# A change to a kernel

A Trainium2 kernel in Tile for eight cores. Each change is traced through the code before it is run; then its result is given, and at the end why.

## The inputs

From the reference program:

~~~python
kernel_name = 'mk_adaln_d2_jaxref_r8_508d01'
~~~

The reference program's inputs, by name, type and shape, before any split over the cores:

~~~text
L0_attn_x: bfloat16 [32, 256, 128]
L0_attn_Wq: bfloat16 [128, 128]
L0_attn_bq: bfloat16 [128]
L0_attn_Wk: bfloat16 [128, 128]
L0_attn_bk: bfloat16 [128]
L0_attn_Wv: bfloat16 [128, 128]
L0_attn_bv: bfloat16 [128]
L0_attn_Wo: bfloat16 [128, 128]
L0_attn_bo: bfloat16 [128]
L0_attn_slopes: bfloat16 [16]
L0_ffn_router_weight: bfloat16 [128, 16]
L0_ffn_gate_up_proj: bfloat16 [16, 128, 128]
L0_ffn_gate_up_proj_bias: bfloat16 [16, 128]
L0_ffn_down_proj: bfloat16 [16, 64, 128]
L0_ffn_down_proj_bias: bfloat16 [16, 128]
L0_c: bfloat16 [32, 128]
L0_wmod: bfloat16 [128, 768]
L1_attn_W_query: bfloat16 [16, 128, 8]
L1_attn_W_key: bfloat16 [16, 128, 8]
L1_attn_W_val: bfloat16 [16, 128, 8]
L1_attn_W_out: bfloat16 [16, 8, 128]
L1_ffn_router_w: bfloat16 [16, 128]
L1_ffn_Wg: bfloat16 [16, 128, 64]
L1_ffn_Wu: bfloat16 [16, 128, 64]
L1_ffn_Wd: bfloat16 [16, 64, 128]
L1_ffn_Sg: bfloat16 [128, 256]
L1_ffn_Su: bfloat16 [128, 256]
L1_ffn_Sd: bfloat16 [256, 128]
L1_ffn_shared_gate_w: bfloat16 [128, 1]
L1_c: bfloat16 [32, 128]
L1_wmod: bfloat16 [128, 768]
~~~

## The kernel

This version passes the check below.

~~~python
import functools
import math
from contextlib import ExitStack
import numpy as np
import concourse.bass as bass
from concourse import mybir
from concourse.kernels.custom_comms.operand import DstId, remote_transfer
from concourse.libnrt import (
    PhysicalAddress,
    get_dma_mask_from_physical,
    logical_to_physical_core_id,
)
AF = mybir.ActivationFunctionType
ALU = mybir.AluOpType
F32 = mybir.dt.float32
BF = mybir.dt.bfloat16
HF = mybir.dt.float16
RSQ8 = 1.0 / math.sqrt(8.0)
CORES = ("core_a", "core_b", "hbm")
PEF = 0.85
GLIM = 7.0 * 1.702 / (1.0 + math.exp(-7.0 * 1.702))
def input_shard_spec():
    return {
        "L0_attn_x": (CORES, None, None),
        "L0_c": (CORES, None),
        "L1_c": (CORES, None),
    }
@functools.cache
def _route(logical, node_parity):
    rank = logical % 8
    ps = logical_to_physical_core_id(logical, node_parity, trn_type="TRN2")
    pd = logical_to_physical_core_id(logical - rank, node_parity, trn_type="TRN2")
    return rank, PhysicalAddress.from_phys(pd), get_dma_mask_from_physical(ps, pd)
def kernel(tc, ins, outs):
    with ExitStack() as es:
        _body(tc, ins, outs[0], es)
def _body(tc, ins, out, es):
    nc = tc.nc
    V, S, G, T = nc.vector, nc.scalar, nc.gpsimd, nc.tensor
    cst = es.enter_context(tc.sbuf_pool(name="cst", bufs=1))
    wk = es.enter_context(tc.sbuf_pool(name="wk", bufs=2))
    psc = es.enter_context(tc.psum_pool(name="psc", bufs=2))
    pcp = es.enter_context(tc.psum_pool(name="pc", bufs=1))
    pfp = es.enter_context(tc.psum_pool(name="pf", bufs=3))
    drp = es.enter_context(tc.tile_pool(name="dr", bufs=2, space=bass.MemoryType.DRAM))
    def c_tile(shape, dt, name):
        return cst.tile(shape, dt, name=name)
    es.enter_context(tc.manual_schedule(engines={
        mybir.EngineType.PE, mybir.EngineType.DVE, mybir.EngineType.Pool, mybir.EngineType.Activation}))
    def load(dst, src, eng=None):
        (eng or nc.sync).dma_start(out=dst, in_=src)
    x0 = c_tile([128, 8, 128], BF, "x0")
    xr = ins["L0_attn_x"].rearrange("b (p t) d -> p b (t d)", t=2)
    arrive = {}
    def first(key, dst, src):
        load(dst, src)
        arrive[key] = 3.0 + .38 * len(arrive)
    cT = c_tile([128, 2, 4], BF, "cT")
    wm = [c_tile([128, 768], BF, f"wm{l}") for l in range(2)]
    wqkvo = c_tile([128, 4, 128], BF, "wqkvo")
    bq = c_tile([128, 1], BF, "bq")
    bcol = c_tile([128, 1], BF, "bcol")
    bo = c_tile([1, 128], BF, "bo")
    slp = c_tile([128, 16], BF, "slp")
    def first_x(b):
        first(f"x{b}", x0[:, 2 * b:2 * b + 2, :].rearrange("p t d -> p (t d)"), xr[:, b])
    first("c0", cT[:, 0], ins["L0_c"].rearrange("b d -> d b"))
    first_x(0)
    first("Wq", wqkvo[:, 0, :], ins["L0_attn_Wq"][:, :])
    first("wm0", wm[0][:], ins["L0_wmod"][:, :])
    first("Wk", wqkvo[:, 1, :], ins["L0_attn_Wk"][:, :])
    first("bq", bq[:], ins["L0_attn_bq"][:].unsqueeze(1))
    first("Wv", wqkvo[:, 2, :], ins["L0_attn_Wv"][:, :])
    first("slp", slp[:], ins["L0_attn_slopes"][:].partition_broadcast(128))
    first_x(1)
    first_x(2)
    first("Wo", wqkvo[:, 3, :], ins["L0_attn_Wo"][:, :])
    first("bv", bcol[:], ins["L0_attn_bv"][:].unsqueeze(1))
    first("bo", bo[:], ins["L0_attn_bo"][:].unsqueeze(0))
    first_x(3)
    first("c1", cT[:, 1], ins["L1_c"].rearrange("b d -> d b"))
    first("wm1", wm[1][:], ins["L1_wmod"][:, :])
    rwb = [c_tile([128, 16], BF, "rwb0"), c_tile([128, 1], BF, "rwb1")]
    rw = [c_tile([128, 16], F32, "rw0"), c_tile([128, 17], F32, "rw1")]
    load(rwb[0][:], ins["L0_ffn_router_weight"][:, :])
    gu0 = c_tile([128, 16, 128], BF, "gu0")
    load(gu0[:], ins["L0_ffn_gate_up_proj"].rearrange("e d f -> d e f"))
    gbr = c_tile([128, 16, 64], BF, "gbr")
    ubr = c_tile([128, 16, 64], BF, "ubr")
    gub = ins["L0_ffn_gate_up_proj_bias"].rearrange("e (f t) -> t (e f)", t=2)
    wd = [c_tile([128, 8, 128], BF, "wd0"), c_tile([128, 10, 128], BF, "wd1")]
    load(wd[0][:], ins["L0_ffn_down_proj"].rearrange("(c e) f d -> (e f) c d", e=2))
    db = c_tile([128, 128], BF, "db")
    w1 = c_tile([128, 3, 16, 8], BF, "w1")
    for i, n in enumerate(("query", "key", "val")):
        load(w1[:, i], ins["L1_attn_W_" + n].rearrange("h d k -> d h k"))
    w1o = c_tile([128, 128], BF, "w1o")
    load(w1o[:], ins["L1_attn_W_out"].rearrange("h v e -> (h v) e"))
    rw1r = c_tile([16, 128], BF, "rw1r")
    load(rw1r[:], ins["L1_ffn_router_w"][:, :])
    load(rwb[1][:], ins["L1_ffn_shared_gate_w"][:, :])
    wg1 = c_tile([128, 1280], BF, "wg1")
    wu1 = c_tile([128, 1280], BF, "wu1")
    for t, e, s in ((wg1, "Wg", "Sg"), (wu1, "Wu", "Su")):
        load(t[:, 0:1024].rearrange("p (e f) -> p e f", e=16), ins["L1_ffn_" + e].rearrange("e d f -> d e f"))
        load(t[:, 1024:1280], ins["L1_ffn_" + s][:, :])
    load(wd[1][:, 0:8], ins["L1_ffn_Wd"].rearrange("(c e) f d -> (e f) c d", e=2))
    load(wd[1][:, 8:10], ins["L1_ffn_Sd"].rearrange("(c p) d -> p c d", p=128))
    identf = c_tile([128, 128], F32, "identf")
    identh = c_tile([128, 128], HF, "identh")
    identb = c_tile([128, 128], BF, "identb")
    mhalf = c_tile([128, 1], F32, "mhalf")
    hmask = c_tile([128, 4], F32, "hmask")
    kpi = c_tile([128, 2], mybir.dt.int32, "kpi")
    ones2 = c_tile([128, 256], BF, "ones2")
    kp = c_tile([128, 2], F32, "kp")
    vx = [[c_tile([128, 2, 16, 10], BF if l == 0 else HF, f"vx{l}{b}") for b in range(4)] for l in range(2)]
    ev = [c_tile([128, 7, 256 * n], BF, f"ev{k}") for k, n in enumerate((2, 1, 1))]
    x1 = [c_tile([128, 8, 128], F32, f"x1_{l}") for l in range(2)]
    x2 = [c_tile([128, 8, 128], F32, "x2"), c_tile([128, 8, 128], BF, "y")]
    xin = [x0, x2[0]]
    now = [0.0]
    free = {"V": 0.0, "G": 0.0, "T": 0.0, "S": 0.0}
    psum_free = [0.0, 0.0, 0.0]
    ready_list = []
    LAT = 0.1
    class Task:
        def __init__(self, fn, eng, cost, deps=(), prio=0, al=False, fr=False, gcost=0.0, lat=0.0):
            self.fn, self.eng, self.cost, self.deps, self.prio = fn, eng, cost * (PEF if eng == "T" else 1.0), [x for x in deps if x is not None], prio
            self.al, self.fr, self.gcost, self.lat, self.end = al, fr, gcost, lat, None
            ready_list.append(self)
        def ok(self):
            t = now[0]
            for x in self.deps:
                if x.end is None or x.end + (x.lat if x.eng == self.eng else max(x.lat, LAT)) > t + 1e-9:
                    return False
            return not self.al or min(psum_free) <= t
        def emit(self, eng=None):
            eng = eng or self.eng
            cost = self.gcost if (self.eng in "XN" and eng == "G") else self.cost
            if self.al:
                psum_free[psum_free.index(min(psum_free))] = 1e9
            self.fn(eng) if self.eng in "XN" else self.fn()
            self.end = max(now[0], free[eng]) + cost
            free[eng] = self.end
            if self.fr:
                psum_free[psum_free.index(1e9)] = self.end + LAT
            if self in ready_list:
                ready_list.remove(self)
    def pick(eng):
        if free[eng] > now[0] + 1e-9:
            return
        own = [x for x in ready_list if (x.eng == eng or (eng == "V" and x.eng == "N")) and x.ok()]
        if own:
            return min(own, key=lambda x: x.prio).emit(eng)
        if eng in "VG":
            both = [x for x in ready_list if x.eng == "X" and x.ok()]
            if eng == "G":
                ahead = [x.prio for x in ready_list if x.eng in "VN" and x.ok()]
                both += [x for x in ready_list if x.eng == "N" and x.ok() and sum(p < x.prio for p in ahead) >= 3]
            if both:
                min(both, key=lambda x: x.prio).emit(eng)
    def engine(e):
        return V if e == "V" else G
    def ln_tasks(src, t0, l, k, dst, dep, prio):
        box = {}
        def stats():
            sv = wk.tile([128, 2, 6], F32, name="st", bufs=4)
            mv = box["mv"] = wk.tile([128, 2, 2], F32, name="mv", bufs=4)
            for t in range(2):
                V.bn_stats(sv[:, t, :], src[:, t0 + t, :])
            for t in range(2):
                V.bn_aggr(mv[:, t, :], sv[:, t, :])
        def rstd():
            rs = box["rs"] = wk.tile([128, 2], F32, name="rs", bufs=4)
            G.tensor_scalar(rs[:], box["mv"][:, :, 1], 1e-5, None, ALU.add)
            G.tensor_tensor(rs[:], rs[:], mhalf[:, 0:1].to_broadcast([128, 2]), ALU.pow)
        def norm(e):
            xn = box["xn"] = wk.tile([128, 2, 128], F32 if k else HF, name=f"xn{k}", bufs=3)
            for t in range(2):
                engine(e).tensor_scalar(xn[:, t, :], src[:, t0 + t, :], box["mv"][:, t, 0:1], box["rs"][:, t:t + 1],
                                        ALU.subtract, ALU.mult)
        def tr():
            box["pm"] = pfp.tile([128, 2, 128], F32 if k else HF, name="m_ln", tag="f")
            for t in range(2):
                T.transpose(box["pm"][:, t, :], box["xn"][:, t, :], (identf if k else identh)[:])
        def ev_():
            bb = t0 // 2
            V.tensor_scalar(dst[:], box["pm"][:].rearrange("p t d -> p (t d)"),
                            modc[l][:, k + 1, bb:bb + 1], modc[l][:, k, bb:bb + 1], ALU.mult, ALU.add)
        x = Task(stats, "V", .7, [dep], prio)
        x = Task(rstd, "G", .95, [x, marks["idn"]], prio - .5)
        x = Task(norm, "N", .5, [x], prio, gcost=1.55)
        x = Task(tr, "T", .34 if k else .22, [x, marks["idn"]], prio, al=True)
        return Task(ev_, "V", .34, [x, marks["modc"][l]], prio, fr=True)
    qk = {}
    def pre_tasks(l, b, dep, prio):
        hT = wk.tile([128, 256], HF, name="hT1", bufs=3)
        qm = wk.tile([128, 4, 256], HF, name="qm", bufs=4)
        kT = wk.tile([128, 256], HF, name="kT", bufs=4)
        box = {}
        x = ln_tasks(xin[l], 2 * b, l, 0, hT, dep, prio)
        def qkm():
            pm = box["qk"] = pfp.tile([128, 2, 256], F32, name="m_qk", tag="f")
            T.matmul(pm[:, 0, :], lhsT=wqT[l], rhs=hT[:], start=True, stop=True)
            T.matmul(pm[:, 1, :], lhsT=wkT[l], rhs=hT[:], start=True, stop=True)
        def qke():
            q = box["q"] = wk.tile([128, 256], HF, name="q", bufs=3)
            if l == 0:
                V.tensor_scalar(q[:], box["qk"][:, 0, :], bqf[:], None, ALU.add)
            else:
                V.tensor_copy(q[:], box["qk"][:, 0, :])
        def kke():
            V.tensor_copy(kT[:], box["qk"][:, 1, :])
        def kv():
            pm = box["kv"] = pfp.tile([128, 256], F32, name="m_v", tag="f")
            for kt in range(2):
                T.matmul(pm[:, 128 * kt:128 + 128 * kt], lhsT=hT[:, 128 * kt:128 * kt + 128], rhs=wvT[l], start=True, stop=True)
        def kve():
            pm = box["kv"]
            dst = vx[l][b][:].rearrange("p k h c -> p (k h) c")[:, :, 0:8]
            src = pm[:].rearrange("p (kh d) -> p kh d", d=8)
            if l == 0 and not exact[0]:
                V.tensor_tensor(dst, src, eb[:].rearrange("p k h -> p (k h)").unsqueeze(2).to_broadcast([128, 32, 8]), ALU.mult)
            else:
                V.tensor_copy(dst, src)
        def fin(half):
            for i in (2 * half, 2 * half + 1):
                V.tensor_scalar(qm[:, i, :], box["q"][:], hmask[:, i:i + 1], None, ALU.mult)
        h = x
        x = Task(qkm, "T", .45, [x] + marks["wqk"][l], prio, al=True)
        y = Task(qke, "V", .4, [x], prio)
        y = Task(kke, "V", .34, [y], prio, fr=True)
        y = Task(lambda: fin(0), "V", .4, [y], prio)
        f1 = Task(lambda: fin(1), "V", .4, [y], prio)
        z = Task(kv, "T", .25, [h] + marks["wv"][l], prio, al=True)
        z = Task(kve, "V", .34, [z], prio, fr=True)
        qk[l, b] = (qm, kT, y, f1, z)
    ctxs = {}
    class Unit:
        def __init__(self, mm, act, mm_cost, act_cost, table, after=None):
            self.mm, self.act, self.mc, self.ac, self.table, self.after = mm, act, mm_cost * PEF, act_cost, table, after
    exact = [False]
    zs = [c_tile([128, 4, 32, 2], F32, f"zs{l}") for l in range(2)]
    zc = c_tile([128, 4, 32, 2], F32, "zc")
    zok = c_tile([128, 2], F32, "zok")
    zbf = c_tile([128, 2], BF, "zbf")
    zall = c_tile([128, 8, 2], BF, "zall")
    zmin = c_tile([128, 1], BF, "zmin")
    zint = c_tile([1, 1], mybir.dt.int32, "zint")
    kcol = c_tile([128, 2, 128], F32, "kcol")
    kci = c_tile([128, 2, 128], mybir.dt.int32, "kci")
    sl8 = c_tile([128, 16], F32, "sl8")
    def range_tasks(l):
        lo, hi = ((2.0 ** -40, 2.0 ** 60), (2.0 ** -60, 2.0 ** 100))[l]
        def rng():
            V.tensor_scalar(zc[:], zs[l][:], lo, hi, ALU.max, ALU.min)
            V.tensor_tensor(zc[:], zc[:], zs[l][:], ALU.is_equal)
            V.tensor_reduce(zok[:, l:l + 1], zc[:].rearrange("p b h c -> p (b h c)"), mybir.AxisListType.X, ALU.min)
            if l == 1:
                V.tensor_copy(zbf[:], zok[:])
        Task(rng, "V", .8, [last_cn[0]], 34.5)
    def units_e(l, b):
        qm, kT, _, _, _ = qk[l, b]
        out = []
        for u in range(8):
            i, jp = u // 2, u % 2
            box = {}
            def mm(i=i, jp=jp, box=box):
                s = box["s"] = psc.tile([128, 2, 2, 256], F32, name="s", tag="sc")
                for kt in range(2):
                    for jj in range(2):
                        j = 2 * jp + jj
                        T.matmul(s[:, jj, kt, :], lhsT=kT[32 * j:32 * j + 32, 128 * kt:128 * kt + 128],
                                 rhs=qm[32 * j:32 * j + 32, i, :], start=True, stop=True, tile_position=(32 * j, 0))
            def act(box=box):
                p = box["p"] = wk.tile([128, 2, 2, 256], BF, name="p", bufs=5)
                S.activation(p[:], box["s"][:], AF.Exp, scale=RSQ8)
            def act_exact(i=i, jp=jp, box=box):
                s = psc.tile([128, 2, 2, 256], F32, name="s", tag="sc")
                for jj in range(2):
                    j = 2 * jp + jj
                    for qt in range(2):
                        T.matmul(s[:, jj, qt, :], lhsT=qm[32 * j:32 * j + 32, i, 128 * qt:128 * qt + 128],
                                 rhs=kT[32 * j:32 * j + 32, :], start=True, stop=True, tile_position=(32 * j, 0))
                st, mx = xst, xmx
                for jj in range(2):
                    h = 4 * (2 * jp + jj) + i
                    for qt in range(2):
                        if l == 0:
                            V.scalar_tensor_tensor(st[:, jj, qt, :], kcol[:].rearrange("p t k -> p (t k)"), sl8[:, h:h + 1], s[:, jj, qt, :], ALU.mult, ALU.add)
                        else:
                            V.tensor_copy(st[:, jj, qt, :], s[:, jj, qt, :])
                V.tensor_reduce(mx[:], st[:].rearrange("p j q k -> p (j q) k"), mybir.AxisListType.X, ALU.max)
                V.tensor_tensor(st[:].rearrange("p j q k -> p (j q) k"), st[:].rearrange("p j q k -> p (j q) k"),
                                mx[:].unsqueeze(2).to_broadcast([128, 4, 256]), ALU.subtract)
                pq = xpq
                S.activation(pq[:], st[:], AF.Exp, scale=RSQ8)
                pt = psc.tile([128, 2, 2, 256], HF, name="s", tag="sc")
                for jj in range(2):
                    for kt in range(2):
                        for qt in range(2):
                            T.transpose(pt[:, jj, kt, 128 * qt:128 * qt + 128], pq[:, jj, qt, 128 * kt:128 * kt + 128], identh[:])
                p = box["p"] = wk.tile([128, 2, 2, 256], BF, name="p", bufs=5)
                V.tensor_copy(p[:], pt[:])
            def pv(i=i, jp=jp, box=box, u=u):
                if u == 0:
                    ctxs[l, b] = pcp.tile([128, 2, 16, 10], F32, name="ctx")
                ctx, p = ctxs[l, b], box["p"]
                for jj in range(2):
                    h = 4 * (2 * jp + jj) + i
                    for qt in range(2):
                        for kt in range(2):
                            T.matmul(ctx[:, qt, h, :], lhsT=p[:, jj, kt, 128 * qt:128 * qt + 128], rhs=vx[l][b][:, kt, h, :],
                                     start=(kt == 0), stop=(kt == 1))
            def after(exp, pv=pv, u=u):
                deps = [exp, qk[l, b][4], last_cn[0] if u == 0 else None]
                x = Task(pv, "T", .2, deps, -900)
                if u == 7:
                    chain(l, b, x)
            if exact[0]:
                mm, act = (lambda: None), act_exact
            out.append(Unit(mm, act, .43, .91, 0, after))
        return out
    last_cn = [None]
    cns = []
    def chain(l, b, pv):
        prio = PRIO[l, b]
        box = {}
        def norm():
            ctx = ctxs[l, b]
            rz = wk.tile([128, 2, 16], F32, name="rz")
            if not exact[0]:
                V.tensor_copy(zs[l][:, b], ctx[:, :, :, 8:10].rearrange("p q h c -> p (q h) c"))
            V.reciprocal(rz[:], ctx[:, :, :, 8])
            cn = box["cn"] = wk.tile([128, 2, 128], HF, name="cn")
            V.tensor_tensor(cn[:].rearrange("p q (h d) -> p (q h) d", h=16), ctx[:].rearrange("p q h c -> p (q h) c")[:, :, 0:8],
                            rz[:].rearrange("p q h -> p (q h)").unsqueeze(2).to_broadcast([128, 32, 8]), ALU.mult)
        def tr():
            box["pm"] = pfp.tile([128, 2, 128], HF, name="m_ct", tag="f")
            for qt in range(2):
                T.transpose(box["pm"][:, qt, :], box["cn"][:, qt, :], identh[:])
        def ce():
            box["cT"] = wk.tile([128, 2, 128], HF, name="cT_")
            V.tensor_copy(box["cT"][:], box["pm"][:])
        def wo():
            pm = box["pm"] = pfp.tile([128, 2, 128], F32, name="m_o", tag="f")
            for qt in range(2):
                T.matmul(pm[:, qt, :], lhsT=box["cT"][:, qt, :], rhs=wog[l][:, b, :], start=True, stop=(l == 1))
                if l == 0:
                    T.matmul(pm[:, qt, :], lhsT=ones2[:, 0:128], rhs=bob[:, b, :], start=False, stop=True)
        def res():
            V.tensor_tensor(x1[l][:, 2 * b:2 * b + 2, :], box["pm"][:], xin[l][:, 2 * b:2 * b + 2, :], ALU.add)
        x = last_cn[0] = Task(norm, "V", .75, [pv], -900)
        cns.append(x)
        if len(cns) in (4, 8) and not exact[0]:
            range_tasks(l)
        x = Task(tr, "T", .25, [x], prio, al=True)
        x = Task(ce, "V", .2, [x], prio, fr=True)
        x = Task(wo, "T", .26, [x, marks["wo", l]], prio, al=True)
        x = Task(res, "V", .34, [x], prio, fr=True)
        route_tasks(l, b, x, prio)
    ff = {}
    def route_tasks(l, b, dep, prio):
        nr = 16 if l == 0 else 17
        hF = wk.tile([128, 256], F32, name="hF", bufs=2)
        hT = wk.tile([128, 256], HF, name="hT2", bufs=4)
        f = ff[l, b] = dict(hT=hT)
        box = {}
        x = ln_tasks(x1[l], 2 * b, l, 2, hF, dep, prio)
        def cast(e):
            engine(e).tensor_copy(hT[:], hF[:])
        f["h"] = Task(cast, "N", .2, [x], prio, gcost=.3)
        def rmm():
            pm = box["pm"] = pfp.tile([128, 2, 17], F32, name="m_r", tag="f")
            for t in range(2):
                T.matmul(pm[:, t, 0:nr], lhsT=hF[:, 128 * t:128 * t + 128], rhs=rw[l][:], start=True, stop=True)
        def top2():
            pm = box["pm"]
            m8 = wk.tile([128, 2, 8], F32, name="m8")
            for t in range(2):
                V.max(m8[:, t, :], pm[:, t, 0:16])
            mask = box["mask"] = wk.tile([128, 2, 17], F32, name="mask", bufs=4)
            ms = wk.tile([128, 2, 1], F32, name="ms")
            V.tensor_tensor(ms[:], m8[:, :, 0:1], m8[:, :, 1:2], ALU.add)
            V.tensor_tensor(mask[:, :, 0:16], pm[:, :, 0:16], m8[:, :, 1:2].to_broadcast([128, 2, 16]), ALU.is_ge)
            d = box["d"] = wk.tile([128, 2, 17], F32, name="d")
            V.scalar_tensor_tensor(d[:, :, 0:16], ms[:].to_broadcast([128, 2, 16]), -0.5, pm[:, :, 0:16], ALU.mult, ALU.add)
            if l == 1:
                V.memset(mask[:, :, 16:17], 1.0)
                V.tensor_scalar(d[:, :, 16:17], pm[:, :, 16:17], 0.5, None, ALU.mult)
        def tanh():
            tt = box["tt"] = wk.tile([128, 2, 17], F32, name="tt")
            S.activation(tt[:, :, 0:nr], box["d"][:, :, 0:nr], AF.Tanh)
        def w2():
            w = box["w"] = wk.tile([128, 2, 17], HF, name="w2")
            V.scalar_tensor_tensor(w[:, :, 0:nr], box["tt"][:, :, 0:nr], 1.0, box["mask"][:, :, 0:nr], ALU.add, ALU.mult)
        def wtr():
            box["pm"] = pfp.tile([17, 2, 128], HF, name="m_wT", tag="f")
            for t in range(2):
                T.transpose(box["pm"][0:nr, t, :], box["w"][:, t, 0:nr], identh[:])
        def wout():
            wT = f["wT"] = wTs[b]
            V.tensor_scalar(wT[0:nr, :], box["pm"][0:nr].rearrange("p t q -> p (t q)"), 0.5, None, ALU.mult)
            wdr = drp.tile([17, 256], HF, name="wdr", bufs=4)
            wb = f["wb"] = wk.tile([128, 9, 256], HF, name="wb", bufs=4)
            load(wdr[0:nr, :], wT[0:nr, :])
            for e in range(2):
                load(wb[64 * e:64 * e + 64, 0:8, :], wdr[e:16:2, :].partition_broadcast(64))
            if l == 1:
                load(wb[:, 8, :], wdr[16, :].partition_broadcast(128))
        x = Task(rmm, "T", .2, [x, marks["rw", l]], prio, al=True)
        x = Task(top2, "V", .7, [x], prio, fr=True)
        x = f["tanh"] = Task(tanh, "S", .2, [x], prio)
        x = Task(w2, "V", .15, [x], prio)
        x = Task(wtr, "T", .2, [x], prio, al=True)
        f["w"] = Task(wout, "V", .2, [x], prio, fr=True, lat=6.2)
    def units_s(l, b):
        nch = 8 if l == 0 else 10
        f = ff[l, b]
        hT = f["hT"]
        f["sg"] = wk.tile([128, 10, 256], HF, name="sg", bufs=4)
        sg = f["sg"]
        f["sunits"] = {}
        out = []
        for c0 in range(0, nch, 4):
            n = min(4, nch - c0)
            box = {}
            def mm(c0=c0, n=n, box=box):
                s = box["s"] = psc.tile([128, 4, 256], F32, name="sgp", tag="sc")
                for k in range(n):
                    c = c0 + k
                    if l == 0:
                        wgt = gu0[:].rearrange("p e (f t) -> p e f t", t=2)[:, 2 * c:2 * c + 2, :, 0]
                        T.matmul(s[:, k, :], lhsT=wgt, rhs=hT[:], start=True, stop=False)
                        T.matmul(s[:, k, :], lhsT=gbr[:, 2 * c:2 * c + 2, :].rearrange("p e f -> p (e f)"), rhs=ones2[:, 0:256], start=False, stop=True)
                    else:
                        T.matmul(s[:, k, :], lhsT=wg1[:, 128 * c:128 * c + 128], rhs=hT[:], start=True, stop=True)
            def act(c0=c0, n=n, box=box):
                S.activation(sg[:, c0:c0 + n, :], box["s"][:, 0:n, :], AF.Silu, scale=(1.702 if l == 0 else 1.0))
            def after(x, c0=c0, n=n):
                for c in range(c0, c0 + n):
                    f["sunits"][c] = x
                if c0 + n == nch:
                    up_tasks(l, b)
            out.append(Unit(mm, act, n * .18 * (2 if l == 0 else 1), .06 + .213 * n, 18, after))
        return out
    def up_tasks(l, b):
        prio = PRIO[l, b]
        nst = 4 if l == 0 else 5
        f = ff[l, b]
        hT, sg = f["hT"], f["sg"]
        act = wk.tile([128, 10, 256], HF, name="act", bufs=3)
        us, gws, ucs, gls = {}, {}, {}, {}
        def glin(k):
            gls[k] = wk.tile([128, 2, 256], HF, name="gl", bufs=3)
            V.tensor_scalar(gls[k][:], sg[:, 2 * k:2 * k + 2, :], GLIM, 1.0 / 1.702, ALU.min, ALU.mult)
        def gate_w(k, e):
            wb = f["wb"]
            cs = slice(2 * k, 2 * k + 2)
            gws[k] = wk.tile([128, 2, 256], HF, name="gw", bufs=6)
            wbs = wb[:, cs, :] if k < 4 else wb[:, 8:9, :].to_broadcast([128, 2, 256])
            engine(e).tensor_tensor(gws[k][:], gls[k][:] if l == 0 else sg[:, cs, :], wbs, ALU.mult)
        def u_mm(k):
            u = us[k] = pfp.tile([128, 2, 256], F32, name="u", tag="f")
            for i in range(2):
                c = 2 * k + i
                if l == 0:
                    wup = gu0[:].rearrange("p e (f t) -> p e f t", t=2)[:, 2 * c:2 * c + 2, :, 1]
                    T.matmul(u[:, i, :], lhsT=wup, rhs=hT[:], start=True, stop=False)
                    T.matmul(u[:, i, :], lhsT=ubr[:, 2 * c:2 * c + 2, :].rearrange("p e f -> p (e f)"), rhs=ones2[:, 0:256], start=False, stop=True)
                else:
                    T.matmul(u[:, i, :], lhsT=wu1[:, 128 * c:128 * c + 128], rhs=hT[:], start=True, stop=True)
        def clip(k):
            ucs[k] = wk.tile([128, 2, 256], HF, name="uc", bufs=4)
            V.tensor_scalar(ucs[k][:], us[k][:], -6.0, 8.0, ALU.max, ALU.min)
        def prod(k):
            V.tensor_tensor(act[:, 2 * k:2 * k + 2, :], us[k][:] if l else ucs[k][:], gws[k][:], ALU.mult)
        ps, cl = [], []
        for k in range(nst):
            su = f["sunits"][2 * k + 1]
            pk = prio + .01 * k
            g = Task(functools.partial(glin, k), "V", .21, [f["w"], su, ps[k - 3] if k >= 3 else None], pk) if l == 0 else None
            g = Task(functools.partial(gate_w, k), "X", .34, [g, f["w"], su], pk, gcost=1.11)
            u = Task(functools.partial(u_mm, k), "T", .78 if l == 0 else .4, [f["w"], f["h"]] + ([ps[k - 2]] if k >= 2 else []) + ([g] if l == 1 else []), pk + .02, al=True)
            if l == 0:
                u = Task(functools.partial(clip, k), "V", .6, [u], pk, fr=True)
                ps.append(Task(functools.partial(prod, k), "V", .34, [u, g], pk))
            else:
                ps.append(Task(functools.partial(prod, k), "V", .61, [u, g], pk, fr=True))
        box = {}
        nch = 2 * nst
        def down(t):
            if t == 0:
                box["pm"] = pfp.tile([128, 2, 128], F32, name="m_d", tag="f")
            pm = box["pm"]
            for c in range(nch):
                T.matmul(pm[:, t, :], lhsT=act[:, c, 128 * t:128 * t + 128], rhs=wd[l][:, c, :], start=(c == 0), stop=(l == 1 and c == nch - 1))
            if l == 0:
                T.matmul(pm[:, t, :], lhsT=f["wT"][:, 128 * t:128 * t + 128], rhs=db[:], start=False, stop=True)
        def dmul():
            tmp = box["tmp"] = wk.tile([128, 2, 128], F32, name="tmp")
            V.tensor_tensor(tmp[:], box["pm"][:], gbs[l][:, b:b + 1, :].to_broadcast([128, 2, 128]), ALU.mult)
        def dadd(e):
            engine(e).tensor_tensor(x2[l][:, 2 * b:2 * b + 2, :], box["tmp"][:], x1[l][:, 2 * b:2 * b + 2, :], ALU.add)
        x = Task(lambda: down(0), "T", .086 * (nch + 1), ps[-3:], prio, al=True)
        x = Task(lambda: down(1), "T", .086 * (nch + 1), [x], prio)
        x = Task(dmul, "V", .34, [x], prio, fr=True)
        x = Task(dadd, "N", .34, [x], prio, gcost=.65)
        if l == 0:
            pre_tasks(1, b, x, prio)
    PRIO = {(l, b): 10 * (4 * l + b) for l in range(2) for b in range(4)}
    PRIO[1, 3] = 35
    class Arrival:
        eng, lat = "Q", 0.0
        def __init__(self, key):
            self.end = arrive[key]
    arrive["rw"] = 20.0
    dma = {k: Arrival(k) for k in arrive}
    def ident():
        G.memset(mhalf[:], -0.5)
        G.memset(identf[:], 1.0)
        G.affine_select(out=identf[:], in_=identf[:], compare_op=ALU.is_equal, fill=0.0, base=0, pattern=[[-1, 128]], channel_multiplier=1)
        G.tensor_copy(identh[:], identf[:])
        G.tensor_copy(identb[:], identf[:])
    def iota():
        G.iota(kpi[:], pattern=[[1, 2]], base=0, channel_multiplier=2)
    def hm():
        V.reduce_sum(hmask[:], identf[:].rearrange("p (j i r) -> p i j r", j=4, i=4), axis=mybir.AxisListType.XY)
        V.memset(ones2[:], 1.0)
    idn = Task(ident, "G", 1.0, [], -990)
    iot = Task(iota, "G", .1, [], -980)
    hmt = Task(hm, "V", .5, [idn], -700)
    modc = [c_tile([128, 4, 4], F32, f"modc{l}") for l in range(2)]
    wog = [c_tile([128, 4, 128], HF, f"wog{l}") for l in range(2)]
    gbs = [c_tile([128, 4, 128], F32, f"gbs{l}") for l in range(2)]
    gaps = [c_tile([4, 256], HF, f"gr_{l}") for l in range(2)]
    sel = c_tile([4, 4, 128], BF, "sel")
    bob = c_tile([128, 4, 128], HF, "bob")
    br = c_tile([1, 128], F32, "br")
    wTs = [c_tile([128, 256], HF, f"wT{b}") for b in range(4)]
    sps = [c_tile([128, 2, 4], BF, f"sp{l}") for l in range(2)]
    wt0 = c_tile([128, 4, 128], BF, "wt0")
    bqf = c_tile([128, 1], F32, "bqf")
    slm = c_tile([128, 16], F32, "slm")
    eb = c_tile([128, 2, 16], F32, "eb")
    wqT = [wt0[:, 0, :], w1[:, 0].rearrange("p h k -> p (h k)")]
    wkT = [wt0[:, 1, :], w1[:, 1].rearrange("p h k -> p (h k)")]
    wvT = [wt0[:, 2, :], w1[:, 2].rearrange("p h k -> p (h k)")]
    woT = [wt0[:, 3, :], w1o[:]]
    def silu_c(l, dep, prio):
        ch = c_tile([128, 4], F32, f"ch{l}")
        th = c_tile([128, 4], F32, f"th{l}")
        sc_ = c_tile([128, 4], F32, f"sc_{l}")
        def split():
            V.scalar_tensor_tensor(sc_[:], th[:], 1.0, ch[:], ALU.add, ALU.mult)
            V.tensor_copy(sps[l][:, 0, :], sc_[:])
            V.tensor_tensor(sps[l][:, 1, :], sc_[:], sps[l][:, 0, :], ALU.subtract)
        x = Task(lambda: V.tensor_scalar(ch[:], cT[:, l], 0.5, None, ALU.mult), "V", .1, [dep], prio)
        x = Task(lambda: S.activation(th[:], ch[:], AF.Tanh), "S", .15, [x], prio)
        return Task(split, "V", .35, [x], prio)
    def mod_cols(l, deps, prio):
        box = {}
        def mm():
            pm = box["pm"] = pfp.tile([128, 4, 4], F32, name="m_mod", tag="f")
            for k, i in enumerate((0, 1, 3, 4)):
                for h in range(2):
                    T.matmul(pm[:, k, :], lhsT=wm[l][:, 128 * i:128 * i + 128], rhs=sps[l][:, h, :], start=(h == 0), stop=(h == 1))
        def evac():
            V.tensor_copy(modc[l][:, 0::2, :], box["pm"][:, 0::2, :])
            V.tensor_scalar(modc[l][:, 1::2, :], box["pm"][:, 1::2, :], 1.0, None, ALU.add)
        x = Task(mm, "T", .3, deps, prio, al=True)
        return Task(evac, "V", .2, [x], prio, fr=True)
    def mod_rows(l, deps, prio):
        box = {}
        s2 = c_tile([4, 256], F32, f"s2_{l}")
        ag = c_tile([4, 256], F32, f"ag_{l}")
        def mm():
            pm = box["pm"] = pfp.tile([4, 2, 128], F32, name="m_g", tag="f")
            for k, i in enumerate((2, 5)):
                for h in range(2):
                    T.matmul(pm[:, k, :], lhsT=sps[l][:, h, :], rhs=wm[l][:, 128 * i:128 * i + 128], start=(h == 0), stop=(h == 1))
        def clamp():
            pmf = box["pm"][:].rearrange("p a b -> p (a b)")
            V.tensor_scalar(s2[:], pmf, 0.0, 0.5, ALU.is_ge, ALU.subtract)
            V.scalar_tensor_tensor(ag[:], s2[:], 4.0, pmf, ALU.mult, ALU.mult)
        def clamp2():
            V.scalar_tensor_tensor(gaps[l][:], ag[:], 0.5, s2[:], ALU.max, ALU.mult)
        x = Task(mm, "T", .5, deps, prio, al=True)
        x = Task(clamp, "V", .75, [x], prio, fr=True)
        return Task(clamp2, "V", .34, [x], prio)
    def fold(l, half, deps, prio):
        bs = slice(2 * half, 2 * half + 2)
        box = {}
        def mm():
            ps = box["ps"] = pfp.tile([128, 2, 256], F32, name="gbc", tag="f")
            for b in range(2):
                T.matmul(ps[:, b, :], lhsT=sel[:, 2 * half + b, :], rhs=gaps[l][:], start=True, stop=True)
        def wo_():
            V.tensor_tensor(wog[l][:, bs], box["ps"][:, :, 0:128], woT[l].unsqueeze(1).to_broadcast([128, 2, 128]), ALU.mult)
        def bo_():
            V.tensor_tensor(bob[0:1, bs], box["ps"][0:1, :, 0:128], br[:].unsqueeze(1).to_broadcast([1, 2, 128]), ALU.mult)
        def gb_():
            V.tensor_copy(gbs[l][:, bs], box["ps"][:, :, 128:256])
        x = Task(mm, "T", .47, deps, prio, al=True)
        x = Task(wo_, "V", .34, [x], prio)
        if l == 0:
            x = Task(bo_, "V", .34, [x], prio)
        Task(gb_, "V", .34, [x], prio, fr=True)
        return x
    def tr_w(lo, hi, deps, prio):
        box = {}
        def mm():
            pm = box["pm"] = pfp.tile([128, hi - lo, 128], BF, name="m_wt", tag="f")
            for i in range(lo, hi):
                T.transpose(pm[:, i - lo, :], wqkvo[:, i, :], identb[:])
        x = Task(mm, "T", .11 * (hi - lo), [idn] + deps, prio, al=True)
        return Task(lambda: V.tensor_copy(wt0[:, lo:hi], box["pm"][:]), "V", .07 + .07 * (hi - lo), [x], prio, fr=True)
    def alibi():
        V.tensor_scalar(slm[:], slp[:], 255.0, 0.0, ALU.mult, ALU.max)
        V.tensor_copy(kp[:], kpi[:])
        V.tensor_copy(bqf[:], bq[:])
        for kt in range(2):
            V.scalar_tensor_tensor(eb[:, kt, :], slp[:], kp[:, kt:kt + 1], slm[:], ALU.mult, ALU.subtract)
    def bo_row():
        box = {}
        def mm():
            pm = box["pm"] = pfp.tile([1, 128], F32, name="m_bo", tag="f")
            T.matmul(pm[:], lhsT=bcol[:], rhs=woT[0], start=True, stop=False)
            T.matmul(pm[:], lhsT=ones2[0:1, 0:1], rhs=bo[:], start=False, stop=True)
        x = Task(mm, "T", .35, [wot, dma["bv"], dma["bo"], hmt], 1.2, al=True)
        return Task(lambda: V.tensor_copy(br[:], box["pm"][:]), "V", .2, [x], 1.2, fr=True)
    def rw_t(prio):
        box = {}
        def mm():
            box["pm"] = pfp.tile([128, 16], BF, name="m_rw", tag="f")
            T.transpose(box["pm"][:], rw1r[:], identb[0:16, 0:16])
        def evac():
            V.tensor_copy(rw[1][:, 0:16], box["pm"][:])
            V.tensor_copy(rw[1][:, 16:17], rwb[1][:])
        x = Task(mm, "T", .15, [idn, dma["rw"]], prio, al=True)
        return Task(evac, "V", .15, [x], prio, fr=True)
    def vones(l, b):
        if l == 0:
            G.tensor_copy(vx[0][b][:, :, :, 8:9], eb[:].unsqueeze(3))
            G.memset(vx[0][b][:, :, :, 9:10], 1.0)
        else:
            G.memset(vx[1][b][:, :, :, 8:10], 1.0)
    def sel_copy():
        G.tensor_copy(sel[:], identf[0:4, 0:4].unsqueeze(2).to_broadcast([4, 4, 128]))
        G.memset(bob[:], 0.0)
    x = silu_c(0, dma["c0"], -950)
    mc0 = mod_cols(0, [x, dma["wm0"]], -950)
    wqkt = tr_w(0, 2, [dma["Wq"], dma["Wk"]], -900)
    wvt = tr_w(2, 3, [dma["Wv"]], -880)
    x = Task(alibi, "V", .5, [dma["slp"], dma["bq"], iot], -890)
    ebt = Task(lambda: S.activation(eb[:], eb[:], AF.Exp), "S", .15, [x], -890)
    marks = {"modc": {0: mc0, 1: None}, "wqk": {0: [wqkt, hmt, x], 1: []}, "wv": {0: [wvt, ebt], 1: []}, "idn": idn}
    for b in range(4):
        Task(functools.partial(vones, 0, b), "G", .3, [ebt], -850 if b == 0 else 1)
        pre_tasks(0, b, dma[f"x{b}"], -880 if b == 0 else b)
    selt = Task(sel_copy, "G", 1.0, [idn], .5)
    wot = tr_w(3, 4, [dma["Wo"]], 1.2)
    br_ = bo_row()
    x = mod_rows(0, [mc0], 1.2)
    x = fold(0, 0, [x, selt, br_], 1.2)
    marks["wo", 0] = fold(0, 1, [x], 1.2)
    marks["rw", 0] = Task(lambda: V.tensor_copy(rw[0][:], rwb[0][:]), "V", .1, [dma["rw"]], 4)
    def pads(b):
        if b == 0:
            G.memset(gbr[:].bitcast(F32), 0.0)
            load(gbr[0:1].rearrange("p e f -> p (e f)"), gub[0:1, :])
        elif b == 1:
            G.memset(ubr[:].bitcast(F32), 0.0)
            G.memset(ubr[0:2], 1.0)
            load(ubr[0:1].rearrange("p e f -> p (e f)"), gub[1:2, :])
        elif b == 2:
            G.memset(db[:], 0.0)
            load(db[0:16, :], ins["L0_ffn_down_proj_bias"][:, :])
    for b in range(3):
        Task(functools.partial(pads, b), "G", (.5, 1.4, .2)[b], [], 1.5)
    for b in range(4):
        Task(functools.partial(G.memset, wTs[b][:], 0.0), "G", .3, [], 2)
    def layer1(dep):
        x = silu_c(1, dep, 4)
        Task(functools.partial(vones, 1, 0), "G", .2, [dep], 5)
        x = marks["modc"][1] = mod_cols(1, [x], 4)
        x = mod_rows(1, [x], 4)
        x = fold(1, 0, [x], 4)
        marks["wo", 1] = fold(1, 1, [x], 4)
        marks["rw", 1] = rw_t(4)
    layer1(qk[0, 3][4])
    for b in range(1, 4):
        Task(functools.partial(vones, 1, b), "G", .2, [], 5)
    for e in ev:
        ef = e[:].bitcast(F32)
        for r in range(7):
            Task(functools.partial(G.memset, ef[:, r, :], 0.0), "G", .22, [], 99)
    outr = out.rearrange("(r b) (p t) d -> p r b (t d)", r=8, t=2)
    def send(cc, ev, k, b0, nb, s0=0):
        src = x2[1][:, 2 * b0:2 * b0 + 2 * nb, :].rearrange("p t d -> p (t d)")
        for arm in tc.SwitchCoreId([mybir.EngineType.Pool], n=256):
            rank, pa0, mask = _route(arm.logical, arm.node_id_4 & 1)
            if rank == 0:
                cc.wait_inc(cc.sems[s0 + k], 7 * 8, acquire=[ev[k][:]])
            else:
                eng = [e for e in range(16) if mask >> e & 1][:8]
                cc.remote_dma_fused([remote_transfer(
                    dst_ids=[DstId(rid=pa0.rid, pnc=pa0.pnc)], dma_engine_mask=sum(1 << e for e in eng),
                    remote_sem=cc.sems[s0 + k].sem, src=src, dst=ev[k][:, rank - 1, :])])
        for b in range(nb):
            load(outr[:, 0, b0 + b], x2[1][:, 2 * (b0 + b):2 * (b0 + b) + 2, :].rearrange("p t d -> p (t d)"), S if b else None)
            load(outr[:, 1:8, b0 + b], ev[k][:, :, 256 * b:256 * b + 256], S if b else None)
    def run():
        todo = [(l, b) for l in range(2) for b in range(4)]
        sdone = set()
        sc_free = [0.0, 0.0]
        cur, queue = None, []
        table = 0
        acts = []
        n_done = 0
        while todo or queue or acts or ready_list:
            t = now[0]
            if min(sc_free) <= t and free["T"] <= t and len(acts) < 2:
                if not queue or (queue[0].table == 0 and len(queue) % 4 == 0):
                    for key, f in ff.items():
                        if key not in sdone and f["h"].end is not None and f["h"].end + LAT <= t:
                            sdone.add(key)
                            queue[:0] = units_s(*key)
                            break
                if (not queue and todo and todo[0] in qk and all(x.end is not None and x.end + LAT <= t for x in qk[todo[0]][2:4])):
                    queue = units_e(*todo.pop(0))
                if queue:
                    un = queue.pop(0)
                    sc_free[sc_free.index(min(sc_free))] = 1e9
                    un.mm()
                    free["T"] = t + un.mc
                    acts.append((un, t + un.mc + LAT))
            if free["S"] <= t:
                small = [x for x in ready_list if x.eng == "S" and x.ok()]
                if small:
                    min(small, key=lambda x: x.prio).emit()
                elif acts and acts[0][1] <= t:
                    un, _ = acts.pop(0)
                    start = max(t, free["S"] + 1.28) if un.table != table else t
                    table = un.table
                    un.act()
                    x = Task(lambda: None, "S", 0.0)
                    ready_list.remove(x)
                    x.end = free["S"] = start + un.ac
                    sc_free[sc_free.index(1e9)] = x.end + LAT
                    un.after(x)
            for k in "TVG":
                pick(k)
            now[0] += .05
    run()
    xst = c_tile([128, 2, 2, 256], F32, "xst")
    xmx = c_tile([128, 4], F32, "xmx")
    xpq = c_tile([128, 2, 2, 256], HF, "xpq")
    ev2 = [c_tile([128, 7, 256 * n], BF, f"ew{k}") for k, n in enumerate((2, 1, 1))]
    cc = es.enter_context(tc.collective(replica_groups=[list(range(8))], shared_outs=[e[:] for e in ev + ev2] + [zall[:]], sems=7))
    cc.wait_entry_barrier(synchronizes=[e[:] for e in ev + ev2] + [zall[:]])
    cc.remote_dma_broadcast_einops(zall[:], zbf[:], remote_sem=cc.sems[6], repeat="R p f -> S p R f")
    send(cc, ev, 0, 0, 2)
    send(cc, ev, 1, 2, 1)
    send(cc, ev, 2, 3, 1)
    cc.wait_inc(cc.sems[6], 16, acquire=[zall[:]])
    V.tensor_reduce(zmin[:], zall[:].rearrange("p r l -> p (r l)"), mybir.AxisListType.X, ALU.min)
    zps = pfp.tile([1, 1], F32, name="m_z", tag="f")
    T.matmul(zps[:], lhsT=zmin[:], rhs=ones2[:, 0:1], start=True, stop=True)
    V.tensor_copy(zint[:], zps[:])
    n_ok = nc.values_load(zint[0:1, 0:1], min_val=0, max_val=128)
    with tc.If(n_ok < 128, preferred_fallthrough_block=False):
        exact[0] = True
        qk.clear()
        ff.clear()
        cns.clear()
        last_cn[0] = None
        for b in range(4):
            G.memset(wTs[b][:], 0.0)
            for l in range(2):
                G.memset(vx[l][b][:, :, :, 8:10], 1.0)
        G.iota(kci[:], pattern=[[1, 2], [2, 128]], base=0, channel_multiplier=0)
        V.tensor_copy(kcol[:], kci[:])
        V.tensor_scalar(sl8[:], slp[:], math.sqrt(8.0), None, ALU.mult)
        for b in range(4):
            pre_tasks(0, b, None, b)
        run()
        for k, (b0, nb) in enumerate(((0, 2), (2, 1), (3, 1))):
            send(cc, ev2, k, b0, nb, 3)
~~~

## The check

Each version is built for the chip and then run in the instruction-level simulator with its race detector on. The run must end, and the outputs must be finite and agree with the reference within bounds. A version can fail by a data race, a semaphore race, a deadlock, NaN or inf, wrong values, a read of memory that it has not written, or a refusal by the build. The simulator fills memory that was never written with NaN and refuses most reads of bytes that still belong to an earlier tile. Tile gives a tile its slot at its first write; tiles of one tag take their slots in the order in which the code first writes them, while other ready work may be reordered; a deadlock over slots is found when the kernel is built.

## Change 1, to the kernel above

~~~diff
--- before.py
+++ after.py
@@ -116,6 +116,7 @@
     kp = c_tile([128, 2], F32, "kp")
     vx = [[c_tile([128, 2, 16, 10], BF if l == 0 else HF, f"vx{l}{b}") for b in range(4)] for l in range(2)]
     ev = [c_tile([128, 7, 256 * n], BF, f"ev{k}") for k, n in enumerate((2, 1, 1))]
+    ev2 = [c_tile([128, 7, 256 * n], BF, f"ew{k}") for k, n in enumerate((2, 1, 1))]
     x1 = [c_tile([128, 8, 128], F32, f"x1_{l}") for l in range(2)]
     x2 = [c_tile([128, 8, 128], F32, "x2"), c_tile([128, 8, 128], BF, "y")]
     xin = [x0, x2[0]]
@@ -692,7 +693,7 @@
     layer1(qk[0, 3][4])
     for b in range(1, 4):
         Task(functools.partial(vones, 1, b), "G", .2, [], 5)
-    for e in ev:
+    for e in ev + ev2:
         ef = e[:].bitcast(F32)
         for r in range(7):
             Task(functools.partial(G.memset, ef[:, r, :], 0.0), "G", .22, [], 99)
@@ -757,7 +758,6 @@
     xst = c_tile([128, 2, 2, 256], F32, "xst")
     xmx = c_tile([128, 4], F32, "xmx")
     xpq = c_tile([128, 2, 2, 256], HF, "xpq")
-    ev2 = [c_tile([128, 7, 256 * n], BF, f"ew{k}") for k, n in enumerate((2, 1, 1))]
     cc = es.enter_context(tc.collective(replica_groups=[list(range(8))], shared_outs=[e[:] for e in ev + ev2] + [zall[:]], sems=7))
     cc.wait_entry_barrier(synchronizes=[e[:] for e in ev + ev2] + [zall[:]])
     cc.remote_dma_broadcast_einops(zall[:], zbf[:], remote_sem=cc.sems[6], repeat="R p f -> S p R f")
@@ -770,7 +770,7 @@
     T.matmul(zps[:], lhsT=zmin[:], rhs=ones2[:, 0:1], start=True, stop=True)
     V.tensor_copy(zint[:], zps[:])
     n_ok = nc.values_load(zint[0:1, 0:1], min_val=0, max_val=128)
-    with tc.If(n_ok < 128, preferred_fallthrough_block=False):
+    with tc.If(n_ok < 1000, preferred_fallthrough_block=False):
         exact[0] = True
         qk.clear()
         ff.clear()
~~~

### Trace

1. Hunks in order.
   - Hunk 1 creates `ev2`, three BF tiles "ew0..2" of [128, 7, 512/256/256], in pool `cst` before `x1`.
   - Hunk 2 widens the memset loop from `ev` to `ev + ev2`, which makes 42 Pool tasks instead of 21.
   - Hunk 3 removes the later creation of `ev2`.
   - Hunk 4 changes the guard from `n_ok < 128` to `n_ok < 1000`.

2. Hunks 1 and 3: the shapes, names and pool are unchanged, so the byte total is unchanged. The users `shared_outs`, `synchronizes` and `send(cc, ev2, ...)` all follow the new definition. This closes.

3. Hunk 2: `e[:].bitcast(F32)` turns 512 or 256 BF elements into 256 or 128 floats, and rows r=0..6 cover the tile. The target is SBUF, which Pool may write. Can a memset land after a remote write? `run()` loops until `ready_list` is empty, so all 42 memsets are emitted before `cc.wait_entry_barrier`, whose list names `ev2`. Remote writes to `ev2` come later still. Closed by that barrier.

4. Hunk 4: `values_load(..., min_val=0, max_val=128)` makes the condition always true, so the exact body runs on all eight cores. Whether the builder folds such a comparison is not printed. With equal decisions everywhere, the seven senders and rank 0 all enter the second exchange.

5. Do nonzero ranks read unwritten `ev2`? `load(outr[:, 1:8, b0 + b], ev[k]...)` runs on every rank, while remote data reaches rank 0 only. The new memsets write those bytes on the other ranks. Rank 0 waits for `7 * 8` = 56 on `cc.sems[3..5]`; the first exchange used 0..2 and zall used 6, so each starts fresh within `sems=7`.

6. State at entry: `qk`, `ff`, `cns` and `last_cn` are reset, while `marks` tasks keep their ends. `pre_tasks(0,b,None,b)` reads `x0`, which nothing overwrites. `modc`, `wog`, `gbs`, `rw` and `bob` persist. `wTs` is zeroed again, since layer 1 left row 16 nonzero; `db` is zero in rows 16 up. Columns 8:10 of every `vx` become 1.0, and `kve` now copies values without `eb`. The denominator is therefore the plain sum.

7. Exact scores: `kci[p,a,c]` = a + 2c, and column kt*128+p of kT is token 2p+kt under `(p t)`. First (0,0)→0, middle (1,63)→127, last (1,127)→255 all agree. `st = kcol*sl8 + s` with `sl8` = slope·√8, and Exp scale 1/√8, gives slope·k + s/√8. The row maximum is subtracted, so `xpq` lies in [0,1]. `pt[:, jj, kt, 128*qt...]` restores the key-on-partition layout that `pv` reads. Heads `4*j+i` match in both places.

8. PSUM: `s` takes 4 KiB, two banks; two slots take four, `pf` three, `pc` one: eight. Within `s`, jj selects the bank, so the two row tiles write different banks; the Trainium skill's PSUM page makes only different row tiles in one bank a collision. qt=0 and qt=1 use disjoint columns of one bank, each a complete start/stop group. `pt` is HF with a matching HF identity and 128 unit-step even columns, so pairs align.

9. Can the two "sc" slots lock? Suppose an exact unit A and a Silu unit B are both in `acts`. B's `mm` holds a slot; A's `s` takes the other, then `pt` needs one. If it needs A's slot, A's Vector readers free it. If it needs B's, B's Silu follows A's Exp on ScalarE and needs only matmuls issued earlier on TensorE; Exp needs no `pt`. No cycle appears. B's `sg` slot was released by products of a batch finished before.

10. Does `xst` or `xpq` reuse race across units? Each is one tracked tile, rewritten after the previous unit's Exp and transposes; Tile orders these accesses. The Vector ops of `act_exact` have at most one PSUM input: `s` in `scalar_tensor_tensor` or, in layer 1, in `tensor_copy`, and `pt` in the last copy.

11. The second pass rewrites `x2[1]` while the first `send` may still read it remotely, and rewrites `out`. Both are tile or DRAM accesses that Tile sees: `src=src` is passed to `remote_dma_fused`, and the loads name `out`. How the remote read's completion is tracked is not printed, and this remains the main uncertainty. Rank 0's second `out` stores hold the exact result, which should agree with the reference.

12. No certain fault was found. The riskiest new accesses are the `ev2` reads on nonzero ranks, closed by `for e in ev + ev2`, and the overwrite of `x2[1]`, which rests on dependency tracking. The forecast is a pass, with leftover risk in the newly executed conditional body.

Verdict before the run: it passes the check (chance of passing: 70 in 100).

### Result

The version passed the check.

## Why change 1 passed

A near version read memory that it had not written, or went out of bounds:

~~~text
concourse.bass_interp.WorkerFailure: Worker process crashed during simulation: 2 (exit code 1), 3 (exit code 1), 4 (exit code 1), 5 (exit code 1), 6 (exit code 1), 7 (exit code 1), 8 (exit code 1)
Worker 2 raised RuntimeError: Attempt to read data for sbuf tensor ew0_2764 (id: 446) accessed memory that's uninitialized
(The other workers' errors are in this exception's `raised`, and on stderr.)
~~~

From that version to this one:

~~~diff
--- before.py
+++ after.py
@@ -117,4 +117,5 @@
     vx = [[c_tile([128, 2, 16, 10], BF if l == 0 else HF, f"vx{l}{b}") for b in range(4)] for l in range(2)]
     ev = [c_tile([128, 7, 256 * n], BF, f"ev{k}") for k, n in enumerate((2, 1, 1))]
+    ev2 = [c_tile([128, 7, 256 * n], BF, f"ew{k}") for k, n in enumerate((2, 1, 1))]
     x1 = [c_tile([128, 8, 128], F32, f"x1_{l}") for l in range(2)]
     x2 = [c_tile([128, 8, 128], F32, "x2"), c_tile([128, 8, 128], BF, "y")]
@@ -693,5 +694,5 @@
     for b in range(1, 4):
         Task(functools.partial(vones, 1, b), "G", .2, [], 5)
-    for e in ev:
+    for e in ev + ev2:
         ef = e[:].bitcast(F32)
         for r in range(7):
@@ -758,5 +759,4 @@
     xmx = c_tile([128, 4], F32, "xmx")
     xpq = c_tile([128, 2, 2, 256], HF, "xpq")
-    ev2 = [c_tile([128, 7, 256 * n], BF, f"ew{k}") for k, n in enumerate((2, 1, 1))]
     cc = es.enter_context(tc.collective(replica_groups=[list(range(8))], shared_outs=[e[:] for e in ev + ev2] + [zall[:]], sems=7))
     cc.wait_entry_barrier(synchronizes=[e[:] for e in ev + ev2] + [zall[:]])
~~~

The easiest place to break was the second `send`, inside the `tc.If`. With `min_val=0, max_val=128`, the guard `n_ok < 1000` is always true, so every core runs the exact body and `send(cc, ev2, k, b0, nb, 3)`.

In `send`, the remote destination is `pa0`, rank 0's core, so only rank 0's `ev2` receives rows. The store `load(outr[:, 1:8, b0 + b], ev[k][:, :, 256 * b:256 * b + 256], ...)` stands after the switch and runs on all eight ranks. Seven of them therefore read `ev2` bytes that no peer writes.

`for e in ev + ev2:` fills those bytes: 7 rows in each of 6 tiles, 42 Pool memsets, 21 of them for `ev2`, all emitted before `cc.wait_entry_barrier`. Creating `ev2` early lets the loop name it.

The near version had `for e in ev:` and failed with `sbuf tensor ew0_2764 ... uninitialized`. Workers 2 to 8 crashed, seven of them, which fits the seven ranks that receive nothing. Worker 2's message names the tensor; the others' texts are not printed.

The deciding rule is the check's: bytes never written may as a rule not be read. The kernel before the change also left `ev2` unwritten; its guard `n_ok < 128` kept the body from running when all checks passed.

The trace in hindsight. The forecast was right. Step 5 decided it: every rank executes the `outr[:, 1:8]` store, remote data reaches rank 0 only, and the widened memset writes the rest. Recounts agree: 42 tasks against 21, 7 * 8 = 56, eight PSUM banks, `kci` up to 255.

Step 8 is false in "makes only different row tiles in one bank a collision": the PSUM page also makes any two different engines that access one bank and quadrant at the same time collide. Its conclusion about the two row tiles stands.

Step 4's doubt about folding and step 11's about `x2[1]` rested on unprinted builder code. The pass shows neither broke in the simulator; it settles nothing about the chip. Step 9's slot order was argued, not shown, and the build found no cycle.

To carry over. When a guard is changed so that a seldom-run exchange executes, check on each rank, including those that receive nothing, who wrote every byte of the receive buffer that the code after the per-rank switch reads.
